# A change to a kernel

A Trainium2 kernel in raw Bass. Each change is traced through the code before it is run; then its result is given, and at the end why.

## The inputs

The reference program's inputs, by name, type and shape:

~~~text
x: float32 [128, 64, 128]
ctx_1024: float32 [128, 64, 128]
mask_1xS2_if1: int32 [1, 64]
L0_xattn_ln1_g: float32 [128]
L0_xattn_ln1_b: float32 [128]
L0_xattn_w_qkv: float32 [384, 128]
L0_xattn_w_prj1: float32 [128, 128]
L0_xattn_b_prj1: float32 [128]
L0_xattn_ln2_g: float32 [128]
L0_xattn_ln2_b: float32 [128]
L0_xattn_w_q: float32 [128, 128]
L0_xattn_w_kv: float32 [256, 128]
L0_xattn_w_prj2: float32 [128, 128]
L0_xattn_b_prj2: float32 [128]
L0_xattn_ln3_g: float32 [128]
L0_xattn_ln3_b: float32 [128]
L0_xattn_w_fc1: float32 [512, 128]
L0_xattn_b_fc1: float32 [512]
L0_xattn_w_fc2: float32 [128, 512]
L0_xattn_b_fc2: float32 [128]
L1_xattn_norm_w: float32 [128]
L1_xattn_Wq: float32 [128, 128]
L1_xattn_Wkv: float32 [256, 128]
L1_xattn_Wo: float32 [128, 128]
L2_xattn_Wqkv: float32 [128, 384]
L2_xattn_Wo1: float32 [128, 128]
L2_xattn_bo1: float32 [128]
L2_xattn_g1: float32 [128]
L2_xattn_b1: float32 [128]
L2_xattn_Wq: float32 [128, 128]
L2_xattn_Wk: float32 [128, 128]
L2_xattn_Wv: float32 [128, 128]
L2_xattn_Wo2: float32 [128, 128]
L2_xattn_bo2: float32 [128]
L2_xattn_g2: float32 [128]
L2_xattn_b2: float32 [128]
L2_xattn_W1: float32 [128, 512]
L2_xattn_bf1: float32 [512]
L2_xattn_W2: float32 [512, 128]
L2_xattn_bf2: float32 [128]
L2_xattn_g3: float32 [128]
L2_xattn_b3: float32 [128]
L3_xattn_Wqkv: float32 [128, 384]
L3_xattn_bqkv: float32 [384]
L3_xattn_Wos: float32 [128, 128]
L3_xattn_bos: float32 [128]
L3_xattn_Wq: float32 [128, 128]
L3_xattn_bq: float32 [128]
L3_xattn_Wkv: float32 [128, 256]
L3_xattn_bkv: float32 [256]
L3_xattn_Woc: float32 [128, 128]
L3_xattn_boc: float32 [128]
L3_xattn_W1: float32 [128, 512]
L3_xattn_b1: float32 [512]
L3_xattn_W2: float32 [512, 128]
L3_xattn_b2: float32 [128]
~~~

## The kernel

This version passes the check below. Parts that the changes do not touch are left out, as marked.

~~~python
from contextlib import ExitStack
import numpy as np
import concourse.bass as bass
from concourse import mybir
F32 = mybir.dt.float32
BF16 = mybir.dt.bfloat16
I32 = mybir.dt.int32
ALU = mybir.AluOpType
ACT = mybir.ActivationFunctionType
AX_X = mybir.AxisListType.X
P = 128
SEQS, LEN, DIM = 128, 64, 128
HEADS, HD = 16, 8
HID = 512
PAIRS = SEQS * LEN // P
STREAMS = 16
ROUNDS = PAIRS // STREAMS
LAYERS = 7
PER_ROUND = LAYERS * STREAMS
UNITS = PER_ROUND * ROUNDS
QUADS, SLOTS = 4, 4
HALVES = 2
HCH = HID // P
RING = 4
FAR = 8
V_COLUMNS = 4 * HD
LAG = 1
QKV, TURN_IN, STATS = 3, 4, 5
VALUES, TURN_OUT, OUT = 2, 3, 4
MLP_TURN, UP, DOWN = 5, 6, 7
FIRST = 24
SCALE = float(HD) ** -0.5
MASKED = -1e30
MLP_H_STEP = 5
L0_SELF, L0_CROSS, L1_CROSS, L2_SELF, L2_CROSS, L3_SELF, L3_CROSS = range(LAYERS)
CROSS = {L0_CROSS, L1_CROSS, L2_CROSS, L3_CROSS}
PRE_NORM = {L0_SELF: 1e-5, L0_CROSS: 1e-5, L1_CROSS: 1e-6, L3_SELF: 1e-6, L3_CROSS: 1e-6}
POST_NORM = {L2_SELF: (0, 1e-5), L2_CROSS: (1, 1e-5)}
MLP = {L0_CROSS: 0, L2_CROSS: 1, L3_CROSS: 2}
MLP_PRE_NORM = {L0_CROSS: 1e-5, L3_CROSS: 1e-6}
MLP_POST_NORM = {L2_CROSS: (2, 1e-6)}
GELU = {L0_CROSS: ACT.Gelu, L2_CROSS: ACT.Gelu, L3_CROSS: ACT.Gelu_apprx_tanh}
MASK = {L0_SELF: 0, L2_SELF: 1, L2_CROSS: 2}
QK_BIAS = {L0_SELF: 12, L0_CROSS: 14, L3_SELF: 16, L3_CROSS: 18}
N_BIAS = 20
K_ROW, K_HOME = SLOTS * P, (SLOTS - 1) * P
Q_COLS, K_COLS, V_COLS = slice(0, P), slice(P, 2 * P), slice(2 * P, 3 * P)
CTX_TURN, H_TURN, ATTN_TURN, MLP_TURNED = range(4)
def stream_of(j):
    return j % STREAMS
def behind(j):
    return LAG * STREAMS * (j % 2)
def layer_of(j):
    return (j - behind(j)) % PER_ROUND // STREAMS
def round_of(j):
    return (j - behind(j)) // PER_ROUND
def in_program(n):
    return behind(n) <= n < UNITS + behind(n)
def exists(r, j):
    return not isinstance(r, int) or in_program(PER_ROUND * r + j)
def has_mlp(r, j):
    return exists(r, j) and layer_of(j) in MLP
def turns_of(n):
    return [part for part, there in ((H_TURN, in_program(n + TURN_IN)), (ATTN_TURN, in_program(n - TURN_OUT)),
                                     (MLP_TURNED, in_program(n - MLP_TURN) and layer_of(n - MLP_TURN) in MLP))
            if there]
class Norm:
    def __init__(self, sb, name, eps, steps, root):
        self.stats = sb(f"{name}_stats", [P, RING, 6])
        self.mean_var = sb(f"{name}_mean_var", [P, RING, 2])
        self.mean_sq = sb(f"{name}_mean_sq", [P, RING])
        self.var_eps = sb(f"{name}_var_eps", [P, RING])
        self.rstd = sb(f"{name}_rstd", [P, RING])
        self.normed = sb(f"{name}_normed", [P, RING, DIM])
        self.eps, self.steps, self.root = eps, steps, root
class Signal:
    def __init__(self, sem, per_layer=1, ring=1):
        self.sem = sem
        self.per_layer = [per_layer.get(layer, 0) if isinstance(per_layer, dict) else per_layer
                          for layer in range(LAYERS)]
        self.ring = ring
        self.round = STREAMS // ring * sum(self.per_layer)
        self.table = {}
    def total(self, n):
        if n not in self.table:
            self.table[n] = sum(self.per_layer[layer_of(i)] for i in range(n % self.ring, n + 1, self.ring)
                                if in_program(i))
        return self.table[n]
    def at(self, r, j, m=None):
        short = 0 if m is None else m - self.per_layer[layer_of(j)]
        if isinstance(r, int):
            return self.total(PER_ROUND * r + j) + short
        return r * self.round + (self.total(j) + short)
class PhaseSignal:
    def __init__(self, sem, happens):
        self.sem, self.happens = sem, happens
        self.table = {}
    def total(self, n):
        if n not in self.table:
            self.table[n] = sum(self.happens(i) for i in range(-STATS, n + 1))
        return self.table[n]
    def at(self, r, j):
        if isinstance(r, int):
            return self.total(PER_ROUND * r + j)
        return r * PER_ROUND + self.total(j)
def build(nc, a, out):
    ctx = ExitStack()
    with ctx:
        def sb(name, shape, dt=F32):
            return ctx.enter_context(nc.sbuf_tensor(name, shape, dt))
        def sem(name):
            return ctx.enter_context(nc.semaphore(name))
        def signal(name, per_layer=1, ring=1):
            return Signal(sem(name), per_layer, ring)
# ... lines 115 to 119 left out
        rope_sin = sb("rope_sin", [P, LEN])
        w_q = sb("w_q", [P, LAYERS, DIM])
        w_k = sb("w_k", [P, LAYERS, DIM])
        w_v = sb("w_v", [P, LAYERS, DIM])
        w_o = sb("w_o", [P, LAYERS, DIM])
        w_q_rot = sb("w_q_rot", [P, DIM])
        w_k_rot = sb("w_k_rot", [P, DIM])
        w_1 = sb("w_1", [P, len(MLP), HID])
        w_2 = sb("w_2", [P, len(MLP), HCH, DIM])
        b_v = sb("b_v", [P, LAYERS])
        biases = sb("biases", [P, N_BIAS])
        b_o_rows = sb("b_o_rows", [P, LAYERS, DIM])
        b_2_rows = sb("b_2_rows", [P, len(MLP), DIM])
        post_g = sb("post_g", [P, 3, DIM])
        post_b = sb("post_b", [P, 3, DIM])
        mask_int = sb("mask_int", [P, LEN], I32)
        mask_f = sb("mask_f", [P, LEN])
# ... lines 137 to 142 left out
        bias_sel_bf = sb("bias_sel_bf", [P, N_BIAS], BF16)
        raw = sb("raw", [P, 20, DIM])
        raw_t = sb("raw_t", [P, 8, DIM])
        vecs = sb("vecs", [P, 8])
        natural = sb("natural", [P, 12, DIM])
        natural_b = sb("natural_b", [P, 4])
        order = sb("order", [P, P])
        b_v_wide = sb("b_v_wide", [P, 3, P])
        valid = sb("valid", [P, LEN])
        x_in = sb("x_in", [P, STREAMS, DIM])
        ctx_in = sb("ctx_in", [P, STREAMS, DIM])
        x = sb("x", [P, STREAMS, DIM])
        x_bias = sb("x_bias", [P, STREAMS, DIM])
        ctx_t = sb("ctx_t", [P, STREAMS, P])
        qk_rows = sb("qk_rows", [P, RING, 2, P])
# ... lines 158 to 161 left out
        k_dram = nc.dram_tensor("k_dram", (RING, (P + 1) * K_ROW), F32).ap()
# ... lines 163 to 166 left out
        recip = sb("recip", [P, HEADS])
        attn = sb("attn", [P, 2, DIM])
        turned = sb("turned", [P, 4, P])
        gelu = sb("gelu", [P, HCH, P])
# ... lines 171 to 174 left out
        def banks(name, n=1):
            return ctx.enter_context(nc.psum_tensor(name, [P, n, 512] if n > 1 else [P, 512], F32))
        ps_scores = banks("ps_scores", QUADS)
        ps_scores_t = banks("ps_scores_t")
        ps_out = banks("ps_out")
        ps_wide = banks("ps_wide")
        ps_turn = banks("ps_turn")
        first_in = sem("first_in")
        first_in_pool = sem("first_in_pool")
        consts_in_pool = sem("consts_in_pool")
        consts_in = sem("consts_in")
        setup_mem = sem("setup_mem")
        setup_pe = sem("setup_pe")
        setup_dve = sem("setup_dve")
        ctx_turned = sem("ctx_turned")
        def turns_there(n):
            return 1 if turns_of(n) else 0
        with_mlp = {n: 1 for n in MLP}
        x_loaded = [sem(f"x_loaded{s}") for s in range(STREAMS)]
        ctx_loaded = [sem(f"ctx_loaded{s}") for s in range(STREAMS)]
        stored = [sem(f"stored{s}") for s in range(STREAMS)]
        scores_ready = signal("scores_ready")
        scores_t_ready = signal("scores_t_ready", HALVES)
        pv_ready = signal("pv_ready")
        pv_t_ready = signal("pv_t_ready")
        y_ready = signal("y_ready")
        hidden_ready = signal("hidden_ready", with_mlp)
        mlp_y_ready = signal("mlp_y_ready", with_mlp)
        turns_ready = PhaseSignal(sem("turns_ready"), turns_there)
        rope_in_ready = signal("rope_in_ready", {L1_CROSS: 1})
        qkv_ready = signal("qkv_ready")
        max_done = signal("max_done")
        shifted_ready = signal("shifted_ready", HALVES)
        recip_done = signal("recip_done")
        attn_ready = signal("attn_ready")
        residual_done = signal("residual_done")
        mlp_residual_done = signal("mlp_residual_done", with_mlp)
        post_steps = signal("post_steps", {n: 1 for n in POST_NORM})
        mlp_steps = signal("mlp_steps", {n: 1 for n in MLP_PRE_NORM})
        mlp_post_steps = signal("mlp_post_steps", {n: 1 for n in MLP_POST_NORM})
        pre_steps = signal("pre_steps", {n: 2 if n == L1_CROSS else 1 for n in PRE_NORM})
        rope_steps = signal("rope_steps", {L1_CROSS: 4})
        rope_ready = signal("rope_ready", {L1_CROSS: 1})
        k_written = [signal(f"k_written{c}", 16, RING) for c in range(RING)]
        k_landed = [signal(f"k_landed{c}", 16, RING) for c in range(RING)]
        v_landed = [signal(f"v_landed{c}", 64, FAR) for c in range(FAR)]
        zeroed = sem("zeroed")
        rows_cleared = sem("rows_cleared")
        probs_ready = signal("probs_ready", HALVES)
        pv_copied = signal("pv_copied")
        turned_copied = PhaseSignal(sem("turned_copied"), turns_there)
        gelu_ready = signal("gelu_ready", with_mlp)
        rows_ready = signal("rows_ready", {n: 2 for n in range(LAYERS) if n != L1_CROSS})
        rope_v_ready = signal("rope_v_ready", {L1_CROSS: 1})
        post_rstd = signal("post_rstd", {n: 5 for n in POST_NORM})
        mlp_rstd = signal("mlp_rstd", {n: 3 for n in MLP_PRE_NORM})
        mlp_post_rstd = signal("mlp_post_rstd", {n: 5 for n in MLP_POST_NORM})
        post_x_ready = signal("post_x_ready", {n: 1 for n in POST_NORM})
        mlp_post_x_ready = signal("mlp_post_x_ready", {n: 1 for n in MLP_POST_NORM})
        h_ready = signal("h_ready", {n: 1 for n in PRE_NORM})
        mlp_h_ready = signal("mlp_h_ready", {n: MLP_H_STEP for n in MLP_PRE_NORM})
        pre_rstd = signal("pre_rstd", {n: 2 if n == L1_CROSS else 3 for n in PRE_NORM})
        pre_norm = Norm(sb, "pre", PRE_NORM, pre_steps, pre_rstd)
        mlp_norm = Norm(sb, "mlp", MLP_PRE_NORM, mlp_steps, mlp_rstd)
        post_norm = Norm(sb, "post", {n: e for n, (_, e) in POST_NORM.items()}, post_steps, post_rstd)
        mlp_post_norm = Norm(sb, "mlp_post", {n: e for n, (_, e) in MLP_POST_NORM.items()}, mlp_post_steps,
                             mlp_post_rstd)
        x_bias_ready = signal("x_bias_ready")
        mlp_x_bias_ready = signal("mlp_x_bias_ready", with_mlp)
        def k_windows(c):
            rows = k_dram[c, K_HOME:K_HOME + P * K_ROW]
            return bass.AP(tensor=rows.tensor, offset=rows.offset,
                           ap=[[SLOTS * K_ROW, P // SLOTS], [K_ROW - P, SLOTS], [1, SLOTS * P]])
        def k_rows(c):
            return k_dram[c, 0:P * K_ROW].rearrange("(p x) -> p x", x=K_ROW)
        def v_pairs(f):
            wide = v_rows[:, f, :, :, :]
            step = wide.ap[1][0] + HD
            return bass.AP(tensor=wide.tensor, offset=wide.offset, ap=[wide.ap[0], [step, 2], wide.ap[2], [1, HD]])
        x_dram = a["x"].rearrange("(r n two) t c -> r n (two t) c", two=2, n=STREAMS)
        ctx_dram = a["ctx_1024"].rearrange("(r n two) t c -> r n (two t) c", two=2, n=STREAMS)
        out_dram = out.rearrange("(r n two) t c -> r n (two t) c", two=2, n=STREAMS)
        def of_round(dram, r, s):
            if isinstance(r, int):
                return dram[r, s]
            return dram[bass.ds(r, 1), s, :, :].rearrange("r p c -> (r p) c")
        BODY = range(FIRST, FIRST + PER_ROUND)
        LAST = range(FIRST, PER_ROUND + LAG * STREAMS + DOWN + 2)
        def rounds(eng, phase):
            for j in range(-STATS, FIRST):
                phase(0, j)
            with eng.Fori(0, ROUNDS - 1) as r:
                for j in BODY:
                    phase(r, j)
            for j in LAST:
                phase(ROUNDS - 1, j)
        def pre_source(j):
            return (x_in if layer_of(j) == L0_SELF else x)[:, stream_of(j), :]
        def turned_parts(r, j):
            if isinstance(r, int):
                return turns_of(PER_ROUND * r + j)
            return [H_TURN, ATTN_TURN] + ([MLP_TURNED] if layer_of(j - MLP_TURN) in MLP else [])
        def load_count(r, j):
            return r * 16 + 16 * (round_of(j) + 1)
        def first_round(r, j):
            return isinstance(r, int) and PER_ROUND * r + j < STREAMS + behind(j)
        def attention_x(layer):
            return post_x_ready if layer in POST_NORM else residual_done
        def last_x(layer):
            if layer in MLP:
                return mlp_post_x_ready if layer in MLP_POST_NORM else mlp_residual_done
            return attention_x(layer)
        def col(name, lo=0):
            return a[name][lo:lo + P].unsqueeze(1)
        def row(name):
            return a[name].unsqueeze(0).to_broadcast([P, DIM])
        def chunks(name, n):
            return a[name].rearrange("(n p) c -> p n c", p=P) if n > 1 else a[name]
        loads = [
            (ident[:, :], a["c_ident"]),
# ... lines 295 to 305 left out
        N_FIRST = len(loads)
        loads += [
# ... lines 308 to 329 left out
            (post_b[:, 1, :], row("L2_xattn_b2")), (post_b[:, 2, :], row("L2_xattn_b3")),
            (mask_int[:, :], a["mask_1xS2_if1"].to_broadcast([P, LEN])),
        ]
        for m, name in enumerate(("L0_xattn_b_fc1", "L2_xattn_bf1", "L3_xattn_b1")):
            for c in range(HCH):
                loads.append((biases[:, m * HCH + c:m * HCH + c + 1], col(name, c * P)))
        N_LOADS = len(loads)
        def load_constants(eng, which):
            for n in range(which, N_LOADS, 3):
                done = (first_in_pool if n < N_FIRST else consts_in_pool) if which == 2 else \
                       (first_in if n < N_FIRST else consts_in)
                eng.dma_start(*loads[n]).then_inc(done, 16)
        pool_first, pool_all = len(range(2, N_FIRST, 3)), len(range(2, N_LOADS, 3))
        def wait_first_loads(eng):
            eng.wait_ge(first_in, 16 * (N_FIRST - pool_first))
            eng.wait_ge(first_in_pool, 16 * pool_first)
        def wait_other_loads(eng):
            eng.wait_ge(consts_in, 16 * (N_LOADS - N_FIRST - (pool_all - pool_first)))
            eng.wait_ge(consts_in_pool, 16 * (pool_all - pool_first))
        def by_row(cols):
            return cols.rearrange("p (g d n) -> p g n d", n=SLOTS, d=HD)
        def by_head(cols):
            return cols.rearrange("p (g n d) -> p g n d", n=SLOTS, d=HD)
        def by_parity(cols):
            return cols.rearrange("p (e h d) -> p h e d", e=2, d=HD)
        def by_pair(cols):
            return cols.rearrange("p (h e d) -> p h e d", e=2, d=HD)
# ... lines 357 to 362 left out
        def setup_psum(n):
            bank = ps_scores[:, n // 4, :] if n < 4 * QUADS else ps_scores_t[:, :]
            return bank[:, (n % 4) * P:(n % 4 + 1) * P]
        N_MEM = 13
        STORED_0 = 1
        with nc.Block() as block:
            @block.sync
            def _(sp):
                load_constants(sp, 0)
                def rows_out(r, j):
                    c, f = j % RING, j % FAR
                    rope = layer_of(j) == L1_CROSS
                    if rope:
                        sp.wait_ge(rope_ready.sem, rope_ready.at(r, j))
                    else:
                        sp.wait_ge(rows_ready.sem, rows_ready.at(r, j, 1))
                    sp.dma_start(k_rows(c)[:, K_HOME:], qk_rows[:, c, 1, :]).then_inc(k_written[c].sem, 16)
                    if rope:
                        sp.wait_ge(rope_v_ready.sem, rope_v_ready.at(r, j))
                    else:
                        sp.wait_ge(rows_ready.sem, rows_ready.at(r, j))
                    for e in range(2):
# ... lines 385 to 387 left out
                def spread(r, j):
                    c = j % RING
                    sp.wait_ge(k_written[c].sem, k_written[c].at(r, j))
                    sp.dma_start(k_slots[:, c, :, :], k_windows(c)).then_inc(k_landed[c].sem, 16)
                def load_next(r, j, n):
                    s = stream_of(j)
                    sp.wait_ge(x_bias_ready.sem, x_bias_ready.at(r, j))
                    sp.dma_start(x_in[:, s, :], of_round(x_dram, n, s)).then_inc(x_loaded[s], 16)
                    sp.wait_ge(turns_ready.sem, turns_ready.at(r, j - TURN_IN))
                    sp.dma_start(ctx_in[:, s, :], of_round(ctx_dram, n, s)).then_inc(ctx_loaded[s], 16)
                def store(r, j, n):
                    s = stream_of(j)
                    sp.wait_ge(mlp_residual_done.sem, mlp_residual_done.at(r, j))
                    sp.dma_start(of_round(out_dram, n, s), x[:, s, :]).then_inc(stored[s], 16)
                sp.wait_ge(zeroed, 1)
                for c in range(RING):
                    sp.dma_start(k_rows(c), zeros[:, :]).then_inc(rows_cleared, 16)
                for s in [*range(0, STREAMS, 2), *range(1, STREAMS, 2)]:
                    sp.dma_start(x_in[:, s, :], x_dram[0, s]).then_inc(x_loaded[s], 16)
                    sp.dma_start(ctx_in[:, s, :], ctx_dram[0, s]).then_inc(ctx_loaded[s], 16)
                sp.wait_ge(rows_cleared, 16 * RING)
                def phase(r, j, this, following):
                    if exists(r, j + QKV - 1):
                        spread(r, j + QKV - 1)
                    if exists(r, j + QKV):
                        rows_out(r, j + QKV)
                    i = j - FIRST
                    if following is not None and i >= 0 and layer_of(i) == L0_SELF and in_program(i):
                        load_next(r, i, following)
                    i = j - DOWN - 1
                    if exists(r, i) and layer_of(i) == L3_CROSS:
                        store(r, i, this)
                for j in range(-STATS, FIRST):
                    phase(0, j, 0, None)
                with sp.Fori(0, ROUNDS - 1) as r:
                    this, following = sp.snap(r + 0), sp.snap(r + 1)
                    for j in BODY:
                        phase(r, j, this, following)
                for j in LAST:
                    phase(ROUNDS - 1, j, ROUNDS - 1, None)
                for s in range(STREAMS):
                    sp.wait_ge(stored[s], 16 * ROUNDS + STORED_0)
            @block.gpsimd
            def _(pool):
                load_constants(pool, 2)
                pool.memset(zeros[:, :], 0.0).then_inc(zeroed, 1)
                pool.memset(b_o_rows[:, L1_CROSS, :], 0.0).then_inc(setup_mem, 1)
                pool.memset(biases[:, N_BIAS - len(QK_BIAS) * 2:], 0.0).then_inc(setup_mem, 1)
                pool.memset(bias_wide[:, :], 0.0).then_inc(setup_mem, 1)
                pool.memset(bias_parts[:, :], 0.0).then_inc(setup_mem, 1)
                pool.memset(minus_half[:, :], -0.5).then_inc(setup_mem, 1)
                for value, tile in eps.items():
                    pool.memset(tile[:, :], value).then_inc(setup_mem, 1)
                wait_other_loads(pool)
                pool.wait_ge(setup_dve, SETUP_DVE)
                def inverse_root(r, j, norm):
                    b = j % RING
                    var = norm.mean_sq[:, b:b + 1] if layer_of(j) == L1_CROSS else norm.mean_var[:, b, 1:2]
                    pool.wait_ge(norm.steps.sem, norm.steps.at(r, j))
                    pool.tensor_tensor(norm.var_eps[:, b:b + 1], var, eps[norm.eps[layer_of(j)]][:, :],
                                       ALU.add).then_inc(norm.root.sem, 1)
                    pool.wait_ge(norm.root.sem, norm.root.at(r, j, 1))
                    pool.tensor_tensor(norm.rstd[:, b:b + 1], norm.var_eps[:, b:b + 1], minus_half[:, :],
                                       ALU.pow).then_inc(norm.root.sem, 1)
                def normalised(r, j, norm, src, rms=False):
                    b = j % RING
                    if not rms:
                        pool.tensor_tensor(norm.normed[:, b, :], src, norm.mean_var[:, b, 0:1]
                                           .to_broadcast([P, DIM]), ALU.subtract).then_inc(norm.root.sem, 1)
                        src = norm.normed[:, b, :]
                    pool.wait_ge(norm.root.sem, norm.root.at(r, j, 2 if rms else 3))
                    return pool.tensor_tensor(norm.normed[:, b, :], src, norm.rstd[:, b:b + 1]
                                              .to_broadcast([P, DIM]), ALU.mult)
                def pre_norm_end(r, j):
                    layer = layer_of(j)
                    if layer in PRE_NORM:
                        if isinstance(r, int):
                            pool.wait_ge(turns_ready.sem, turns_ready.at(r, j - RING - TURN_IN))
                        inverse_root(r, j, pre_norm)
                        normalised(r, j, pre_norm, pre_source(j), rms=layer == L1_CROSS) \
                            .then_inc(h_ready.sem, 1)
                def mlp_norm_end(r, j):
                    if layer_of(j) in MLP_PRE_NORM:
                        inverse_root(r, j, mlp_norm)
                        normalised(r, j, mlp_norm, x[:, stream_of(j), :]) \
                            .then_inc(mlp_h_ready.sem, MLP_H_STEP)
                def post_norm_end(r, j, norm, g, ready):
                    s, b = stream_of(j), j % RING
                    inverse_root(r, j, norm)
                    normalised(r, j, norm, x[:, s, :]).then_inc(norm.root.sem, 1)
                    pool.wait_ge(norm.root.sem, norm.root.at(r, j, 4))
                    pool.tensor_tensor(norm.normed[:, b, :], norm.normed[:, b, :], post_g[:, g, :],
                                       ALU.mult).then_inc(norm.root.sem, 1)
                    pool.wait_ge(norm.root.sem, norm.root.at(r, j, 5))
                    pool.tensor_tensor(x[:, s, :], norm.normed[:, b, :], post_b[:, g, :],
                                       ALU.add).then_inc(ready.sem, 1)
                def attention_bias(r, j):
                    layer, s = layer_of(j), stream_of(j)
                    if layer == L0_SELF:
                        pool.wait_ge(x_loaded[s], load_count(r, j))
                        src = x_in
                        if not first_round(r, j):
                            pool.wait_ge(mlp_residual_done.sem, mlp_residual_done.at(r, j - STREAMS))
                    else:
                        before = last_x(layer_of(j - STREAMS))
                        pool.wait_ge(before.sem, before.at(r, j - STREAMS))
                        src = x
                    pool.tensor_tensor(x_bias[:, s, :], src[:, s, :], b_o_rows[:, layer, :],
                                       ALU.add).then_inc(x_bias_ready.sem, 1)
                def mlp_bias(r, j):
                    layer, s = layer_of(j), stream_of(j)
                    pool.wait_ge(attention_x(layer).sem, attention_x(layer).at(r, j))
                    pool.tensor_tensor(x_bias[:, s, :], x[:, s, :], b_2_rows[:, MLP[layer], :],
                                       ALU.add).then_inc(mlp_x_bias_ready.sem, 1)
                def phase(r, j):
                    out, down = j - OUT, j - DOWN
                    if exists(r, j + 1):
                        attention_bias(r, j + 1)
                    if exists(r, down) and layer_of(down) in MLP_POST_NORM:
                        post_norm_end(r, down, mlp_post_norm, MLP_POST_NORM[layer_of(down)][0], mlp_post_x_ready)
                    if exists(r, out) and layer_of(out) in POST_NORM:
                        post_norm_end(r, out, post_norm, POST_NORM[layer_of(out)][0], post_x_ready)
                    if has_mlp(r, out):
                        mlp_norm_end(r, out)
                        mlp_bias(r, out)
                    if exists(r, j + STATS):
                        pre_norm_end(r, j + STATS)
                rounds(pool, phase)
            @block.scalar
            def _(act):
                load_constants(act, 1)
                wait_other_loads(act)
                act.wait_ge(setup_mem, N_MEM)
                act.wait_ge(setup_dve, SETUP_DVE)
                def copy_turned(r, j):
                    act.wait_ge(turns_ready.sem, turns_ready.at(r, j))
                    if exists(r, j + TURN_IN) and layer_of(j + TURN_IN) == L0_SELF:
                        nc.scalar.copy(ctx_t[:, stream_of(j + TURN_IN), :], ps_turn[:, 0:P]).then_inc(ctx_turned, 1)
                    parts = turned_parts(r, j)
                    lo, hi = parts[0], parts[-1] + 1
                    nc.scalar.copy(turned[:, lo:hi, :], ps_turn[:, lo * P:hi * P]
                                   .rearrange("p (n t) -> p n t", t=P)).then_inc(turned_copied.sem, 1)
                def copy_rows(r, j):
                    act.wait_ge(qkv_ready.sem, qkv_ready.at(r, j))
                    nc.scalar.copy(qk_rows[:, j % RING, :, :], ps_wide[:, 0:2 * P].rearrange("p (n t) -> p n t", t=P)) \
                        .then_inc(rows_ready.sem, 1)
                    nc.scalar.copy(v_pairs(j % FAR), ps_wide[:, V_COLS].rearrange("p (e h d) -> p e h d", e=2, d=HD)) \
                        .then_inc(rows_ready.sem, 1)
                def copy_rope_v(r, j):
                    act.wait_ge(qkv_ready.sem, qkv_ready.at(r, j))
                    nc.scalar.copy(v_pairs(j % FAR), ps_turn[:, 0:P].rearrange("p (e h d) -> p e h d", e=2, d=HD)) \
                        .then_inc(rope_v_ready.sem, 1)
                def copy_pv(r, j):
                    act.wait_ge(pv_ready.sem, pv_ready.at(r, j))
                    nc.scalar.copy(pv_sb[:, :, :], ps_out[:, 0:256].rearrange("p (u t) -> p u t", u=2)) \
                        .then_inc(pv_copied.sem, 1)
                def gelus(r, j):
                    act.wait_ge(hidden_ready.sem, hidden_ready.at(r, j))
                    nc.scalar.activation(gelu[:, :, :], ps_wide[:, :].rearrange("p (c t) -> p c t", c=HCH),
                                         GELU[layer_of(j)]).then_inc(gelu_ready.sem, 1)
                def exps(r, j, u):
                    act.wait_ge(scores_t_ready.sem, scores_t_ready.at(r, j, u + 1))
                    nc.scalar.activation(probs[:, u, :, :], ps_scores_t[:, :]
                                         .rearrange("p (h t) -> p h t", h=4), ACT.Exp,
                                         scale=SCALE).then_inc(probs_ready.sem, 1)
                def phase(r, j):
# ... lines 554 to 557 left out
                    if exists(r, j + QKV):
                        if layer_of(j + QKV) == L1_CROSS:
                            copy_rope_v(r, j + QKV)
                        else:
                            copy_rows(r, j + QKV)
                    if exists(r, j - 1):
# ... lines 564 to 570 left out
            def _(pe):
# ... lines 572 to 590 left out
                def scores(r, j):
                    layer, c = layer_of(j), j % RING
                    if layer == L1_CROSS:
                        pe.wait_ge(rope_ready.sem, rope_ready.at(r, j))
                    pe.wait_ge(k_landed[c].sem, k_landed[c].at(r, j))
                    pe.wait_ge(shifted_ready.sem, shifted_ready.at(r, j - 1))
                    for g in range(QUADS):
                        of_g = slice(32 * g, 32 * g + 32)
                        for b in range(2):
                            ins = nc.tensor.matmul(ps_scores[64 * b:64 * b + 64, g, 0:256],
                                                   qk_rows[of_g, c, 0, 64 * b:64 * b + 64],
                                                   k_slots[of_g, c, :, 64 * b:64 * b + 64],
                                                   start=True, stop=layer not in MASK)
                    if layer in MASK:
                        for half in range(2):
                            for g in range(QUADS):
                                of_g = slice(32 * g, 32 * g + 32)
                                for b in range(2):
                                    ins = nc.tensor.matmul(ps_scores[64 * b:64 * b + 64, g, 0:256],
                                                           half_ident[of_g, half, :],
                                                           half_mask[of_g, half, MASK[layer], :].unsqueeze(1)
                                                           .to_broadcast([32, SLOTS, LEN]),
                                                           start=False, stop=half == 1)
                    ins.then_inc(scores_ready.sem, 1)
# ... lines 615 to 627 left out
                def transposes(r, j, u):
                    pe.wait_ge(shifted_ready.sem, shifted_ready.at(r, j, u + 1))
                    if u:
                        pe.wait_ge(probs_ready.sem, probs_ready.at(r, j, 1))
                    for h in range(4):
                        ins = nc.tensor.transpose(ps_scores_t[:, h * P:(h + 1) * P],
                                                  shifted[:, j % 2, u, h * P:(h + 1) * P], ident[:, :])
                    ins.then_inc(scores_t_ready.sem, 1)
                def turned_free(r, j):
                    pe.wait_ge(turned_copied.sem, turned_copied.at(r, j - 1))
                def wide_read(r, j):
                    if exists(r, j):
                        if layer_of(j) == L1_CROSS:
                            pe.wait_ge(rope_steps.sem, rope_steps.at(r, j))
                        else:
                            pe.wait_ge(rows_ready.sem, rows_ready.at(r, j))
                def qkv(r, j):
                    layer = layer_of(j)
                    tokens = turned[:, H_TURN, :]
                    kv_tokens = ctx_t[:, stream_of(j), :] if layer in CROSS else tokens
                    if exists(r, j - 1) and layer_of(j - 1) == L1_CROSS:
                        pe.wait_ge(rope_steps.sem, rope_steps.at(r, j - 1))
                    biased = layer in QK_BIAS
                    if biased:
                        nc.tensor.matmul(ps_wide[:, 0:2 * P], bias_parts[:, :],
                                         bias_sel_bf[:, QK_BIAS[layer]:QK_BIAS[layer] + 2].unsqueeze(2)
                                         .to_broadcast([P, 2, P]), start=True, stop=False)
                    nc.tensor.matmul(ps_wide[:, Q_COLS], w_q[:, layer, :], tokens, start=not biased, stop=not biased)
                    nc.tensor.matmul(ps_wide[:, K_COLS], w_k[:, layer, :], kv_tokens, start=not biased, stop=True)
                    if layer == L1_CROSS:
                        nc.tensor.matmul(ps_wide[:, 256:384], w_q_rot[:, :], tokens, start=True, stop=True)
                        nc.tensor.matmul(ps_wide[:, 384:512], w_k_rot[:, :], kv_tokens, start=True, stop=True) \
                            .then_inc(rope_in_ready.sem, 1)
                    dst = ps_wide[:, V_COLS]
                    if layer == L1_CROSS:
                        residuals_read(r, j - QKV)
                        dst = ps_turn[:, 0:P]
                    nc.tensor.matmul(dst, kv_tokens, w_v[:, layer, :], start=True, stop=True).then_inc(qkv_ready.sem, 1)
                def residuals_read(r, j):
                    pe.wait_ge(residual_done.sem, residual_done.at(r, j - OUT))
                    pe.wait_ge(mlp_residual_done.sem, mlp_residual_done.at(r, j - DOWN))
                def mlp_down(r, j):
                    pe.wait_ge(gelu_ready.sem, gelu_ready.at(r, j))
                    for c in range(HCH):
                        ins = nc.tensor.matmul(ps_turn[:, 256:384], gelu[:, c, :], w_2[:, MLP[layer_of(j)], c, :],
                                               start=c == 0, stop=c == HCH - 1)
                    ins.then_inc(mlp_y_ready.sem, 1)
                def project(r, j):
                    nc.tensor.matmul(ps_turn[:, P:2 * P], turned[:, ATTN_TURN, :], w_o[:, layer_of(j), :],
                                     start=True, stop=True).then_inc(y_ready.sem, 1)
                def pv_t(r, j):
                    pe.wait_ge(pv_copied.sem, pv_copied.at(r, j))
                    for u in range(HALVES):
                        ins = nc.tensor.transpose(ps_out[:, 256 + u * P:256 + (u + 1) * P], pv_sb[:, u, :],
                                                  ident[:, :])
                    ins.then_inc(pv_t_ready.sem, 1)
                def mlp_up(r, j):
                    m = MLP[layer_of(j)]
                    wide_read(r, j + UP + QKV)
                    nc.tensor.matmul(ps_wide[:, :], bias_parts[:, :], bias_sel_bf[:, m * HCH:(m + 1) * HCH]
                                     .unsqueeze(2).to_broadcast([P, HCH, P]), start=True, stop=False)
                    for c in range(HCH):
                        ins = nc.tensor.matmul(ps_wide[:, c * P:(c + 1) * P], w_1[:, m, c * P:(c + 1) * P],
                                               turned[:, MLP_TURNED, :], start=False,
                                               stop=c == HCH - 1)
                    ins.then_inc(hidden_ready.sem, 1)
                def turns(r, j):
                    residuals_read(r, j)
                    if exists(r, j + QKV) and layer_of(j + QKV) == L1_CROSS:
                        pe.wait_ge(rope_v_ready.sem, rope_v_ready.at(r, j + QKV))
                    if has_mlp(r, j - MLP_TURN):
                        unit = j - MLP_TURN
                        layer = layer_of(unit)
                        if layer in MLP_PRE_NORM:
                            pe.wait_ge(mlp_h_ready.sem, mlp_h_ready.at(r, unit))
                            src = mlp_norm.normed[:, unit % RING, :]
                        else:
                            pe.wait_ge(attention_x(layer).sem, attention_x(layer).at(r, unit))
                            src = x[:, stream_of(unit), :]
                        ins = nc.tensor.transpose(ps_turn[:, 384:512], src, ident[:, :])
                    if exists(r, j + TURN_IN):
                        unit = j + TURN_IN
                        layer, s = layer_of(unit), stream_of(unit)
                        if layer in PRE_NORM:
                            pe.wait_ge(h_ready.sem, h_ready.at(r, unit))
                            src = pre_norm.normed[:, unit % RING, :]
                        else:
                            if layer_of(unit - STREAMS) in POST_NORM:
                                pe.wait_ge(post_x_ready.sem, post_x_ready.at(r, unit - STREAMS))
                            src = x[:, s, :]
                        if layer == L0_SELF:
                            pe.wait_ge(ctx_loaded[s], load_count(r, unit))
                            nc.tensor.transpose(ps_turn[:, 0:P], ctx_in[:, s, :], ident[:, :])
                        ins = nc.tensor.transpose(ps_turn[:, P:2 * P], src, ident[:, :])
                    if exists(r, j - TURN_OUT):
                        if not exists(r, j - VALUES):
                            pe.wait_ge(attn_ready.sem, attn_ready.at(r, j - TURN_OUT))
                        ins = nc.tensor.transpose(ps_turn[:, 256:384], attn[:, (j - TURN_OUT) % 2, :], ident[:, :])
                    ins.then_inc(turns_ready.sem, 1)
                def phase(r, j):
# ... lines 728 to 733 left out
                    turned_free(r, j)
                    if not turned_parts(r, j - 1):
                        residuals_read(r, j - 1)
                    if has_mlp(r, j - DOWN):
# ... lines 738 to 752 left out
            def _(dve):
# ... lines 754 to 761 left out
                def step(ins):
                    done[0] += 1
                    ins.then_inc(setup_dve, 1)
                def settle():
                    dve.wait_ge(setup_dve, done[0])
                dve.wait_ge(setup_pe, 1)
                def like(dst, src):
                    if len(dst.shape) == 2:
                        return src
                    return by_pair(src) if dst.shape[2] == 2 else by_head(src)
                for n in range(8):
                    dst = by_row(raw_t[:, n, :]) if n in (0, 1, 3) else raw_t[:, n, :]
                    step(v.tensor_copy(dst, like(dst, setup_psum(n))))
                assert done[0] == SETUP_RAW_T
                for n, (dst, vec) in enumerate(scaled_to):
                    step(v.tensor_scalar(dst, like(dst, setup_psum(n)), vecs[:, vec:vec + 1], None, ALU.mult))
                for n, dst in enumerate(copied_to):
                    step(v.tensor_copy(dst, like(dst, setup_psum(len(scaled_to) + n))))
# ... lines 780 to 787 left out
                for i, layer in enumerate((0, 5, 6)):
                    step(v.tensor_copy(b_v_wide[:, i, :], b_v[:, layer:layer + 1].to_broadcast([P, P])))
                assert done[0] == SETUP_WIDE
                for w, w_rot in ((w_q, w_q_rot), (w_k, w_k_rot)):
                    src = w[:, L1_CROSS, :].rearrange("p (g a x) -> p g a x", a=2, x=SLOTS * HD // 2)
                    dst = w_rot[:, :].rearrange("p (g a x) -> p g a x", a=2, x=SLOTS * HD // 2)
                    step(v.tensor_scalar(dst[:, :, 0, :], src[:, :, 1, :], -1.0, None, ALU.mult))
                    step(v.tensor_copy(dst[:, :, 1, :], src[:, :, 0, :]))
                for i in range(4):
                    step(v.tensor_copy(by_parity(w_v[:, 3 + i, :]), by_pair(natural[:, 8 + i, :])))
                for i in range(8):
                    w = w_k if i % 2 else w_q
                    step(v.tensor_copy(by_row(w[:, 3 + i // 2, :]), by_head(natural[:, i, :])))
                for g in range(QUADS):
# ... lines 802 to 805 left out
                settle()
                step(v.tensor_tensor(valid[:, :], causal[:, :], mask_f[:, :], ALU.mult))
                settle()
                for i, src in enumerate((causal, valid, mask_f)):
                    step(v.tensor_scalar(mask_bias[:, i, :], src[:, :], -1.0, -MASKED, ALU.add, ALU.mult))
                settle()
                for g in range(QUADS):
# ... lines 813 to 827 left out
                step(v.tensor_copy(bias_parts[0:32, :], bias_mid[0:32, :]))
                step(v.tensor_tensor(bias_left[:, :], ps_out[:, 0:P], bias_mid[:, :], ALU.subtract))
                settle()
                step(v.tensor_copy(bias_mid[:, :], bias_left[:, :]))
                settle()
                step(v.tensor_copy(bias_parts[32:64, :], bias_mid[32:64, :]))
                step(v.tensor_tensor(bias_left[:, :], bias_left[:, :], bias_mid[:, :], ALU.subtract))
                settle()
                step(v.tensor_copy(bias_parts[64:96, :], bias_left[64:96, :]))
                assert done[0] == SETUP_DVE, done[0]
                settle()
                def norm_begin(r, j, norm, src):
                    b = j % RING
                    v.bn_stats(norm.stats[:, b, :], src)
                    dve.drain()
                    v.bn_aggr(norm.mean_var[:, b, :], norm.stats[:, b, :]).then_inc(norm.steps.sem, 1)
                    if layer_of(j) == L1_CROSS:
                        dve.wait_ge(norm.steps.sem, norm.steps.at(r, j, 1))
                        v.scalar_tensor_tensor(out=norm.mean_sq[:, b:b + 1], in0=norm.mean_var[:, b, 0:1],
                                               scalar=norm.mean_var[:, b, 0:1], in1=norm.mean_var[:, b, 1:2],
                                               op0=ALU.mult, op1=ALU.add).then_inc(norm.steps.sem, 1)
                def pre_norm_begin(r, j):
                    layer, s = layer_of(j), stream_of(j)
                    if layer not in PRE_NORM:
                        return
                    if layer == L0_SELF:
                        dve.wait_ge(x_loaded[s], load_count(r, j))
                    else:
                        before = last_x(layer_of(j - STREAMS))
                        dve.wait_ge(before.sem, before.at(r, j - STREAMS))
                    dve.wait_ge(h_ready.sem, h_ready.at(r, j - RING))
                    norm_begin(r, j, pre_norm, pre_source(j))
                def mlp_norm_begin(r, j):
                    if layer_of(j) in MLP_PRE_NORM:
                        dve.wait_ge(residual_done.sem, residual_done.at(r, j))
                        dve.wait_ge(mlp_h_ready.sem, mlp_h_ready.at(r, j - RING))
                        norm_begin(r, j, mlp_norm, x[:, stream_of(j), :])
                def rope_products(r, j):
                    dve.wait_ge(rope_in_ready.sem, rope_in_ready.at(r, j))
                    cos = rope_cos[:, :].unsqueeze(1).to_broadcast([P, 2, LEN])
                    sin = rope_sin[:, :].unsqueeze(1).to_broadcast([P, 2, LEN])
                    def two(t):
                        return t.rearrange("p (b t) -> p b t", b=2)
                    for i in range(2):
                        v.tensor_tensor(two(rope_a[:, i, :]), two(ps_wide[:, i * P:(i + 1) * P]), cos,
                                        ALU.mult).then_inc(rope_steps.sem, 1)
                        v.tensor_tensor(two(rope_b[:, i, :]), two(ps_wide[:, 256 + i * P:384 + i * P]), sin,
                                        ALU.mult).then_inc(rope_steps.sem, 1)
                def rope_sum(r, j):
                    dve.wait_ge(rope_steps.sem, rope_steps.at(r, j))
                    v.tensor_tensor(qk_rows[:, j % RING, :, :], rope_a[:, :, :], rope_b[:, :, :],
                                    ALU.add).then_inc(rope_ready.sem, 1)
                def maxima(r, j):
                    dve.wait_ge(scores_ready.sem, scores_ready.at(r, j))
                    v.tensor_reduce(row_max[:, :].rearrange("p (g n) -> p g n", n=SLOTS),
                                    ps_scores[:, :, 0:256].rearrange("p g (n k) -> p g n k", k=LEN),
                                    AX_X, ALU.max).then_inc(max_done.sem, 1)
                def shift(r, j, u):
                    dve.wait_ge(max_done.sem, max_done.at(r, j))
                    v.tensor_tensor(shifted[:, j % 2, u, :].rearrange("p (g n k) -> p g n k", n=SLOTS, k=LEN),
                                    ps_scores[:, 2 * u:2 * u + 2, 0:256].rearrange("p g (n k) -> p g n k", k=LEN),
                                    row_max[:, 8 * u:8 * u + 8].rearrange("p (g n) -> p g n", n=SLOTS).unsqueeze(3)
                                    .to_broadcast([P, 2, SLOTS, LEN]), ALU.subtract).then_inc(shifted_ready.sem, 1)
                def normalise(r, j):
                    dve.wait_ge(pv_t_ready.sem, pv_t_ready.at(r, j))
                    view = ps_out[:, 256:512].rearrange("p (h w e d) -> p h w e d", w=2, e=2, d=HD)
                    v.reciprocal(recip[:, :].rearrange("p (h e) -> p h e", e=2),
                                 view[:, :, 1, :, 0]).then_inc(recip_done.sem, 1)
                    dve.wait_ge(recip_done.sem, recip_done.at(r, j))
                    v.tensor_tensor(attn[:, j % 2, :].rearrange("p (h e d) -> p h e d", e=2, d=HD), view[:, :, 0, :, :],
                                    recip[:, :].rearrange("p (h e) -> p h e", e=2).unsqueeze(3)
                                    .to_broadcast([P, HEADS // 2, 2, HD]), ALU.mult).then_inc(attn_ready.sem, 1)
                def residual(r, j):
                    layer, s = layer_of(j), stream_of(j)
                    dve.wait_ge(y_ready.sem, y_ready.at(r, j))
                    dve.wait_ge(x_bias_ready.sem, x_bias_ready.at(r, j))
                    if layer == L0_SELF:
                        dve.wait_ge(stored[s], r * 16 + 16 * round_of(j) + STORED_0)
                    v.tensor_tensor(x[:, s, :], ps_turn[:, P:2 * P], x_bias[:, s, :],
                                    ALU.add).then_inc(residual_done.sem, 1)
                    if layer in POST_NORM:
                        dve.wait_ge(residual_done.sem, residual_done.at(r, j))
                        dve.wait_ge(post_x_ready.sem, post_x_ready.at(r, j - RING))
                        norm_begin(r, j, post_norm, x[:, s, :])
                def mlp_residual(r, j):
                    layer, s = layer_of(j), stream_of(j)
                    dve.wait_ge(mlp_y_ready.sem, mlp_y_ready.at(r, j))
                    dve.wait_ge(y_ready.sem, y_ready.at(r, j + DOWN - OUT))
                    dve.wait_ge(mlp_x_bias_ready.sem, mlp_x_bias_ready.at(r, j))
                    v.tensor_tensor(x[:, s, :], ps_turn[:, 256:384], x_bias[:, s, :],
                                    ALU.add).then_inc(mlp_residual_done.sem, 1)
                    if layer in MLP_POST_NORM:
                        dve.wait_ge(mlp_residual_done.sem, mlp_residual_done.at(r, j))
                        dve.wait_ge(mlp_post_x_ready.sem, mlp_post_x_ready.at(r, j - RING))
                        norm_begin(r, j, mlp_post_norm, x[:, s, :])
                def phase(r, j):
                    rope = exists(r, j + QKV) and layer_of(j + QKV) == L1_CROSS
                    if exists(r, j):
                        maxima(r, j)
# ... lines 927 to 943 left out
SETUP_RAW_T = 8
SETUP_WIDE = SETUP_RAW_T + 9 + 11 + 4 + 3
SETUP_BIAS = SETUP_WIDE + 4 + 12 + 10 + 1 + 11 + 1 + 3
SETUP_DVE = SETUP_BIAS + 3 + 7
def constants():
# ... lines 949 to 951 left out
    inv_freq = (np.float32(1.0) / np.float32(10000.0) ** (np.arange(half, dtype=np.float32) / np.float32(half))).astype(np.float32)
    angle = (np.arange(LEN, dtype=np.float32)[None, :] * inv_freq[(c // SLOTS % half)][:, None]).astype(np.float32)
    bias = np.arange(N_BIAS)
    return {
        "c_biases": ((c[:, None] % 32 == bias[None, :]) & (c[:, None] < 96)).astype(np.float32),
        "c_ident": np.eye(P, dtype=np.float32),
        "c_order": (row_of[:, None] == c[None, :]).astype(np.float32),
        "c_causal": ((c[:, None] % LEN) >= np.arange(LEN)[None, :]).astype(np.float32),
        "c_cos": np.cos(angle).astype(np.float32),
        "c_sin": np.sin(angle).astype(np.float32),
    }
def kernel(**inputs):
# ... lines 964 to 967 left out
    for name, value in {**inputs, **constants()}.items():
        value = np.ascontiguousarray(value)
        arrays[f"in_{name}"] = value
        aps[name] = nc.dram_tensor(f"in_{name}", value.shape, mybir.dt.from_np(value.dtype),
                                   kind="ExternalInput").ap()
    out = nc.dram_tensor("out_0", (SEQS, LEN, DIM), F32, kind="ExternalOutput").ap()
# ... lines 974 to 977 left out
~~~

## The check

Each version is built for the chip and then run in the instruction-level simulator with its race detector on. The run must end, and the outputs must be finite and agree with the reference within bounds. A version can fail by a data race, a semaphore race, a deadlock, NaN or inf, wrong values, a read of memory that it has not written, or a refusal by the build. The simulator fills memory that was never written with NaN and refuses most reads of bytes that still belong to an earlier tile.

## Change 1, to the kernel above

~~~diff
--- before.py
+++ after.py
@@ -226,14 +226,14 @@
         gelu_ready = signal("gelu_ready", with_mlp)
         rows_ready = signal("rows_ready", {n: 2 for n in range(LAYERS) if n != L1_CROSS})
         rope_v_ready = signal("rope_v_ready", {L1_CROSS: 1})
-        post_rstd = signal("post_rstd", {n: 5 for n in POST_NORM})
-        mlp_rstd = signal("mlp_rstd", {n: 3 for n in MLP_PRE_NORM})
-        mlp_post_rstd = signal("mlp_post_rstd", {n: 5 for n in MLP_POST_NORM})
+        post_rstd = signal("post_rstd", {n: 4 for n in POST_NORM})
+        mlp_rstd = signal("mlp_rstd", {n: 2 for n in MLP_PRE_NORM})
+        mlp_post_rstd = signal("mlp_post_rstd", {n: 4 for n in MLP_POST_NORM})
         post_x_ready = signal("post_x_ready", {n: 1 for n in POST_NORM})
         mlp_post_x_ready = signal("mlp_post_x_ready", {n: 1 for n in MLP_POST_NORM})
         h_ready = signal("h_ready", {n: 1 for n in PRE_NORM})
         mlp_h_ready = signal("mlp_h_ready", {n: MLP_H_STEP for n in MLP_PRE_NORM})
-        pre_rstd = signal("pre_rstd", {n: 2 if n == L1_CROSS else 3 for n in PRE_NORM})
+        pre_rstd = signal("pre_rstd", {n: 2 for n in PRE_NORM})
         pre_norm = Norm(sb, "pre", PRE_NORM, pre_steps, pre_rstd)
         mlp_norm = Norm(sb, "mlp", MLP_PRE_NORM, mlp_steps, mlp_rstd)
         post_norm = Norm(sb, "post", {n: e for n, (_, e) in POST_NORM.items()}, post_steps, post_rstd)
@@ -451,13 +451,11 @@
                                        ALU.pow).then_inc(norm.root.sem, 1)
                 def normalised(r, j, norm, src, rms=False):
                     b = j % RING
-                    if not rms:
-                        pool.tensor_tensor(norm.normed[:, b, :], src, norm.mean_var[:, b, 0:1]
-                                           .to_broadcast([P, DIM]), ALU.subtract).then_inc(norm.root.sem, 1)
-                        src = norm.normed[:, b, :]
-                    pool.wait_ge(norm.root.sem, norm.root.at(r, j, 2 if rms else 3))
-                    return pool.tensor_tensor(norm.normed[:, b, :], src, norm.rstd[:, b:b + 1]
-                                              .to_broadcast([P, DIM]), ALU.mult)
+                    pool.drain()
+                    if rms:
+                        return pool.tensor_scalar(norm.normed[:, b, :], src, norm.rstd[:, b:b + 1], None, ALU.mult)
+                    return pool.tensor_scalar(norm.normed[:, b, :], src, norm.mean_var[:, b, 0:1],
+                                              norm.rstd[:, b:b + 1], ALU.subtract, ALU.mult)
                 def pre_norm_end(r, j):
                     layer = layer_of(j)
                     if layer in PRE_NORM:
@@ -475,10 +473,10 @@
                     s, b = stream_of(j), j % RING
                     inverse_root(r, j, norm)
                     normalised(r, j, norm, x[:, s, :]).then_inc(norm.root.sem, 1)
-                    pool.wait_ge(norm.root.sem, norm.root.at(r, j, 4))
+                    pool.wait_ge(norm.root.sem, norm.root.at(r, j, 3))
                     pool.tensor_tensor(norm.normed[:, b, :], norm.normed[:, b, :], post_g[:, g, :],
                                        ALU.mult).then_inc(norm.root.sem, 1)
-                    pool.wait_ge(norm.root.sem, norm.root.at(r, j, 5))
+                    pool.wait_ge(norm.root.sem, norm.root.at(r, j, 4))
                     pool.tensor_tensor(x[:, s, :], norm.normed[:, b, :], post_b[:, g, :],
                                        ALU.add).then_inc(ready.sem, 1)
                 def attention_bias(r, j):
~~~

### Trace

1. Hunks in order.
- Hunk 1: per-layer totals of four root semaphores. `post_rstd` and `mlp_post_rstd` go 5 to 4, `mlp_rstd` 3 to 2, `pre_rstd` 3 to 2 (L1_CROSS stays at 2).
- Hunk 2: `normalised`. The subtract with its root increment and the wait at 3 (2 for rms) go. `pool.drain()` and one `tensor_scalar` take their place. It touches `normed`, `mean_var`, `rstd` and the source `x` or `x_in`.
- Hunk 3: `post_norm_end` waits at steps 3 and 4 instead of 4 and 5.

2. Do the totals match the increments? `inverse_root` increments root twice (add, pow).
- Pre norm: the result increments `h_ready`, so root gets 2 per unit, rms or not. The table says 2.
- MLP norm: the result increments `mlp_h_ready` by 5, root gets 2. The table says 2.
- Post norms: add 1, pow 2, `normalised(...).then_inc(norm.root.sem, 1)` 3, gain multiply 4. The bias add increments `ready.sem`. The table says 4.
All four agree.

3. Do the partial waits land on the right values? `at(r, j, m)` is total(j) + m - per_layer.
- For the first post unit total is 4, so m = 1, 3, 4 give 1, 3, 4. The second gives 5, 7, 8.
- For pre units with 2 each, unit n counted from 0 waits `at(r, j, 1)` = 2n+1: 1, 3, 5.
- Inside the loop `self.round` is STREAMS / 1 * sum. For `pre_rstd` that is 16 * (5 layers * 2) = 160 per round. A round produces 80 pre units, 160 increments.
- For `post_rstd` it is 16 * 8 = 128, matching 32 units of 4. For `mlp_rstd`, 16 * 4 = 64, matching 32 units of 2. For `mlp_post_rstd`, 64, matching 16 units of 4.
- The trailing calls use an int r and the table, which counts the same units.
Every wait can be met, in the first, middle and last round.

4. Could a different increment meet the wait at 2n+1? Only Pool increments root in the printed code. At that wait exactly 2n+1 increments have been issued, and pow of unit n comes after it in program order. The value therefore demands every earlier one. The post waits at 3 and 4 likewise equal the number issued so far.

5. Is `rstd` written before the new instruction reads it? The removed wait at 3 (or 2) ordered pow before the multiply. Its place is taken by `pool.drain()`, directly after pow in the issue stream. The Trainium skill's PSUM page says that a drain waits for the engine to go fully idle, unlike an increment on a nop. Pow has thus completed on all cores when `tensor_scalar` starts. The GPSIMD page warns that consecutive Pool instructions are no barrier between cores. Here each core reads only its own partitions of `rstd`, and the drain stands between as well. No stale read is left.

6. What of the subtract's intermediate in `normed`? It no longer exists, so the pair through `normed` has gone too. For post norms the gain multiply reads `normed` after the wait at 3, which counts the `tensor_scalar` itself. The bias add waits at 4. That chain is closed by semaphores.

7. Is the new operand form legal? `tensor_scalar(out, src, mean, rstd, ALU.subtract, ALU.mult)` has the position order of the setup call `v.tensor_scalar(mask_bias[:, i, :], src[:, :], -1.0, -MASKED, ALU.add, ALU.mult)`. The rms form matches the setup call with `vecs[:, vec:vec + 1], None, ALU.mult`. Shapes: `mean_var[:, b, 0:1]` is [128, 1], `rstd[:, b:b + 1]` is [128, 1], both F32; source and output are [128, 128] F32. All lie in SBUF, so Pool's ban from PSUM is not touched. The skill does not list tensor_scalar among Pool operations by name and states no refusal either; the engine runs elementwise kernels on each core's own partitions. A small uncertainty remains. The arithmetic is (src - mean) * rstd, the same value as before.

8. Can DVE overwrite `mean_var` while it is being read? Previously the subtract read it before the multiply; now the final instruction does. `pre_norm_begin` waits `h_ready.at(r, j - RING)`, incremented by that very instruction. If unit j - 4 has no pre norm, the total still covers the slot's latest earlier user. The MLP case waits `mlp_h_ready.at(r, j - RING)`, raised by the same instruction. Post norms wait for `post_x_ready` or `mlp_post_x_ready`, which come later still. Slot b returns only after four units, so these waits suffice.

9. Are `rstd` and `var_eps` safe from Pool's own next use? Pow at unit j+4 rewrites the `rstd` slot read at j. Before it stands the wait on root at the add of j+4. When unit j+2 also has that norm, its drain stands between too. The units of one norm run in program order and that wait on the add of j+4 demands every earlier Pool instruction, the read at j included, so a core cannot overwrite its own partitions' scalar early. The next add to `var_eps` follows a pow that the drain at j completed.

10. Does the later read of the source collide with a writer of `x_in`? The read at unit i happens in Pool phase i-5. `load_next` for i runs in SP phase i+24 after `x_bias_ready.at(r, i)`, raised in Pool phase i-1. Take i = 0: unit 1 is outside the program, but unit 2 is L0_SELF and drains in phase -3, before the bias add of phase -1. Take i = 14: unit 15 is outside, unit 16 is L0_CROSS and drains in phase 11, before phase 13. Take i = 31: unit 32 is L1_CROSS, a pre norm, and drains in phase 27, before phase 30. The refill is ordered after the read.

11. Does it collide with a writer of `x`? For pre norm the residual needs the scores and the turn, and `turns` waits `h_ready.at(r, unit)`. For MLP norm `turns` waits `mlp_h_ready.at(r, unit)`, then `mlp_up`, gelu and `mlp_down` precede `mlp_residual`. For post norm the writer is Pool's own bias add, after the waits at 3 and 4. These close on the new instruction's completion.

12. Can the new write to `normed` meet PE's read from four units back? The old subtract wrote `normed` after the `norm.steps` wait and, for the pre norm outside the loop, after `turns_ready.at(r, j - RING - TURN_IN)`. The new write comes after the same waits, and after a drain, hence no earlier. The removed root wait concerned Pool alone. In the loop the order passes through DVE's `steps` signal, behind DVE work on residuals whose y needs later turns; part of DVE's phase is left out, but no edge from PE was taken away.

13. Can the drain block? It waits only for Pool instructions already issued, add and pow among them, whose waits are met. No other engine is needed, so no cycle is added.

14. Weighing. The counts agree in all three hunks, and no ordering edge used by another engine is lost. The riskiest new access is `tensor_scalar` reading `rstd[:, b:b + 1]` right after pow, closed by `pool.drain()`. Its read of `mean_var` is closed by `dve.wait_ge(h_ready.sem, h_ready.at(r, j - RING))`. What remains is the builder's acceptance of the Pool form and the left-out lines. The expectation is that the version will pass.

Verdict before the run: it passes the check (chance of passing: 88 in 100).

### Result

The version passed the check.

## Why change 1 passed

A near version deadlocked:

~~~text
DeadlockException: Deadlock detected!
simulate(): machine quiescent with 15 timeline(s) still parked — deadlock:
  Core 0: PL waits for an instruction of its own.
  The program has branches, so an instruction said to be still to come may never run.
  Core 0: PL is stuck at I-3792 (TensorTensor, kernel.py:477): post_rstd (Sem202) is 3 and must be >= 4. PL I-3782 (TensorTensor, kernel.py:447) adds 1 on each pass of its loop, and PL is stuck in that loop at I-3792; 255 more instructi
~~~

From that version to this one:

~~~diff
--- before.py
+++ after.py
@@ -227,7 +227,7 @@
         rows_ready = signal("rows_ready", {n: 2 for n in range(LAYERS) if n != L1_CROSS})
         rope_v_ready = signal("rope_v_ready", {L1_CROSS: 1})
-        post_rstd = signal("post_rstd", {n: 5 for n in POST_NORM})
+        post_rstd = signal("post_rstd", {n: 4 for n in POST_NORM})
         mlp_rstd = signal("mlp_rstd", {n: 2 for n in MLP_PRE_NORM})
-        mlp_post_rstd = signal("mlp_post_rstd", {n: 5 for n in MLP_POST_NORM})
+        mlp_post_rstd = signal("mlp_post_rstd", {n: 4 for n in MLP_POST_NORM})
         post_x_ready = signal("post_x_ready", {n: 1 for n in POST_NORM})
         mlp_post_x_ready = signal("mlp_post_x_ready", {n: 1 for n in MLP_POST_NORM})
@@ -474,8 +474,8 @@
                     inverse_root(r, j, norm)
                     normalised(r, j, norm, x[:, s, :]).then_inc(norm.root.sem, 1)
-                    pool.wait_ge(norm.root.sem, norm.root.at(r, j, 4))
+                    pool.wait_ge(norm.root.sem, norm.root.at(r, j, 3))
                     pool.tensor_tensor(norm.normed[:, b, :], norm.normed[:, b, :], post_g[:, g, :],
                                        ALU.mult).then_inc(norm.root.sem, 1)
-                    pool.wait_ge(norm.root.sem, norm.root.at(r, j, 5))
+                    pool.wait_ge(norm.root.sem, norm.root.at(r, j, 4))
                     pool.tensor_tensor(x[:, s, :], norm.normed[:, b, :], post_b[:, g, :],
                                        ALU.add).then_inc(ready.sem, 1)
~~~

The place most likely to break was the bookkeeping of the root semaphores after one increment was removed from each non-rms norm. The rule, from the code: `Signal.at(r, j, m)` gives `total(j) + m - per_layer`, so the table entry must equal the increments per unit, and each m must not exceed those issued before the wait.

In `post_norm_end` these are add 1, pow 2, `tensor_scalar` 3 and gain multiply 4; the bias add increments `ready.sem`. With `{n: 4 for n in POST_NORM}`, the waits at 3 and 4 ask for 3 and 4 on the first unit, 7 and 8 on the second.

The near version kept 5 in the tables and waited at 4 and 5. Its first wait asked for 5 + 4 - 5 = 4 with three increments issued. The message says so: `post_rstd` "is 3 and must be >= 4", with Pool waiting for an instruction of its own. The stuck TensorTensor at kernel.py:477 is the gain multiply, by the line numbers of the diff above, and it is the instruction that would supply the fourth.

The ordering of `rstd` moved from the removed wait to `pool.drain()`, issued after pow. The Trainium skill's PSUM page says a drain waits until the engine is fully idle. The near version holds the same drain, so comparing the two versions does not test that line.

The trace in hindsight. The forecast was right. Step 2 decided it, recounting four root increments per post-norm unit and two per pre or MLP norm unit; step 3 carried this to 160, 128, 64 and 64 per round, which recount correctly. The result settles the doubt in step 7: the build accepts `pool.tensor_scalar` with two [P, 1] scalar operands. Step 12 leaned on the left-out part of DVE's phase for the order inside the loop; the pass shows no race there in the simulator. A run on a chip: not run.

To carry over. When a fused instruction removes a semaphore increment, recount the increments per unit and compare them with both the total in the table and every partial wait that follows. Then find what now orders the operand that the removed wait protected, here the drain between pow and `tensor_scalar`.
